# A change to a kernel

A Trainium2 kernel in raw Bass. Each change is traced through the code before it is run; then its result is given, and at the end why.

## The inputs

From the reference program:

~~~python
kernel_name = 'mk_seq_preln_d1_jaxref_r2_746ca2'
~~~

The reference program's inputs, by name, type and shape:

~~~text
L0_attn_x: float32 [8, 1024, 512]
L0_attn_w_qkv: float32 [512, 1536]
L0_attn_wo: float32 [512, 512]
L0_attn_lambda_q1: float32 [32]
L0_attn_lambda_q2: float32 [32]
L0_attn_lambda_k1: float32 [32]
L0_attn_lambda_k2: float32 [32]
L0_attn_norm_w: float32 [16, 32]
L0_ffn_fast_b: float32 [16, 16]
L0_ffn_w_fc: float32 [2048, 512]
L0_ffn_w_proj: float32 [512, 2048]
L0_ffn_u: float32 [2048, 16]
L0_ffn_v: float32 [16, 512]
L0_ffn_gate: float32 []
~~~

## The kernel

This version passes the check below. Parts that the changes do not touch are left out, as marked.

~~~python
import numpy as np
import concourse.bass as bass
from concourse import mybir
from contextlib import ExitStack
F32 = mybir.dt.float32
FR = mybir.dt.float32r
BF16 = mybir.dt.bfloat16
I32 = mybir.dt.int32
ALU = mybir.AluOpType
ACT = mybir.ActivationFunctionType
AX = mybir.AxisListType
B, S, E, H, HD = 8, 1024, 512, 16, 32
HID, RANK = 2048, 16
NP = H // 2
# ... lines 15 to 18 left out
RING, NPB = 2, 4
NPAIR = B * NP
NSLOT = 16 * NPAIR
NC = 2 * B
NB2 = B * S // 512
TILES = (0, 4, 1, 5, 2, 6, 3, 7)
PIECES = {0: (0, 0, 6), 1: (0, 6, 12), 2: (1, 0, 8), 3: (1, 8, 12), 4: (2, 0, 6), 5: (2, 6, 12)}
STG = 8
# ... lines 27 to 29 left out
def n_add(P, j, t):
    return (2 * P + j) * 7 + max(t, 1)
# ... lines 32 to 44 left out
def build(nc, x, wqkv, wo, lq1, lq2, lk1, lk2, norm_w, fast_b, w_fc, w_proj, u, v, gate, out):
    x2d = nc.dram_tensor("x2_scratch", [B * S, E], F32, kind="Internal").ap()
    qsc = nc.dram_tensor("q_scratch", [2, 4, 8, 3, 16, S], F32, kind="Internal").ap()
    ksc = nc.dram_tensor("k_scratch", [2, 4, 8, 3, 16, S], F32, kind="Internal").ap()
    vsc = nc.dram_tensor("v_scratch", [2, NP, 128, 8, 64], F32, kind="Internal").ap()
    out_rows = out.rearrange("b s e -> (b s) e")
    with ExitStack() as top:
        ps = top.enter_context(nc.psum_tensor("ps", [128, 8, 512], F32))
        def sem(name):
            return top.enter_context(nc.semaphore(name))
        def sbuf(ctx, name, shape, dt=F32):
            return ctx.enter_context(nc.sbuf_tensor(name, shape, dt))
        ident = sbuf(top, "ident", [128, 128])
        small = sbuf(top, "small", [128, 64])
# ... lines 59 to 83 stand in the diff
        on = sbuf(g1, "on", [128, E])
        oth = sbuf(g1, "oth", [128, 4, 128], FR)
        otl = sbuf(g1, "otl", [128, 4, 128], FR)
# ... lines 87 to 94 left out
        rs = sbuf(g1, "rs", [128, 16])
        ln_t = sbuf(g1, "ln_t", [128, 24])
        nmx = sbuf(g1, "nmx", [128, 28])
# ... lines 98 to 147 stand in the diff
        s_stg = [sem(f"s_stg{k}") for k in range(2)]
        s_vsg = [sem(f"s_vsg{k}") for k in range(2)]
        s_ring = [sem(f"s_ring{k}") for k in range(RING)]
# ... lines 151 to 157 stand in the diff
        s_pool, s_cst, s_wh, s_wl, s_woh, s_wol, s_lame, s_lamv = (
            sem(n) for n in ("s_pool", "s_cst", "s_wh", "s_wl", "s_woh", "s_wol", "s_lame", "s_lamv"))
        s_lnv, s_lna = sem("s_lnv"), sem("s_lna")
        s_xt, s_xth, s_xtl, s_tile, s_qh, s_ql, s_qx, s_v, s_flv, s_flp = (
            sem(n) for n in ("s_xt", "s_xth", "s_xtl", "s_tile", "s_qh", "s_ql", "s_qx", "s_v", "s_flv", "s_flp"))
        s_sc, s_exp, s_add, s_pv, s_gpe, s_gdve = (
            sem(n) for n in ("s_sc", "s_exp", "s_add", "s_pv", "s_gpe", "s_gdve"))
# ... lines 165 to 170 stand in the diff
            sem(n) for n in ("s_yt", "s_yh", "s_yl", "s_zp", "s_za", "s_zv", "s_up", "s_rb", "s_sb", "s_hh", "s_hl",
                             "s_dn", "s_dfin", "s_fo", "s_res"))
        def stage(Q):
            return stp[:, Q % STG] if Q < 16 else stg[:, Q % 2]
        def stored(e, Q):
            if Q < 16:
                e.wait_ge(s_stp[Q % STG], 48 * (Q // STG + 1))
            else:
                e.wait_ge(s_stg[Q % 2], 48 * (Q // 2 - 7))
        wqk = wqkv.rearrange("(k p) n -> p k n", p=128)
        nwr = norm_w.rearrange("(p h) d -> h d p", h=2)
        wsrc = [w_fc[i * 512:(i + 1) * 512, :].rearrange("(t p) e -> p t e", p=128) for i in range(4)] + \
               [w_proj[i * 128:(i + 1) * 128, :] for i in range(4)]
# ... lines 184 to 195 stand in the diff
            e.memset(eps5, 1e-5).then_inc(s_pool, 1)
            e.memset(eps6, 1e-6).then_inc(s_pool, 1)
            e.wait_ge(s_pool, 4)
            e.affine_select(out=ident[:], in_=ident[:], compare_op=ALU.not_equal, fill=1.0, base=0,
                            pattern=[[-1, 128]], channel_multiplier=1).then_inc(s_pool, 1)
            e.affine_select(out=ind[:], in_=ind[:], compare_op=ALU.is_ge, fill=0.0, base=0, pattern=[[-16, 8]],
                            channel_multiplier=1).then_inc(s_pool, 1)
# ... lines 203 to 214 stand in the diff
                e.wait_ge(s_xt, 4 * C)
            e.dma_start(xin[:], x_chunk(C)).then_inc(s_x, 16)
        def sync_store_qk(e, b, c, i):
            m, Q = TILES[i], (2 * b + c) * 8 + i
            sc = (qsc if m < 4 else ksc)[b % 2, m % 4]
            e.wait_ge(s_qh, Q + 1)
            e.wait_ge(s_ql, Q + 1)
            if c == 0 and b >= 2:
                last = (b - 2) * NP + 2 * (m % 4)
# ... lines 224 to 228 left out
        def sync_store_v(e, b, c, st):
            t, V = 4 * c + st, (2 * b + c) * 4 + st
            e.wait_ge(s_v, V + 1)
            if b >= 2 and t in (0, 4):
                last = (b - 1) * NP - 1
# ... lines 234 to 268 left out
        def sync_shift(e, P):
# ... lines 270 to 274 left out
            for hh in range(2):
                for c in range(2):
                    row = 64 * hh + 48 + c
# ... lines 278 to 287 stand in the diff
            b, p = divmod(X, NP)
            if d == 13:
                if X:
                    e.wait_ge(s_x2, 16 * X)
                e.dma_start(xr[:], x[b].rearrange("(d g) e -> g d e", g=32)[4 * p:4 * p + 4]).then_inc(s_xr, 16)
            if d == 16:
                e.wait_ge(s_x2v, X + 1)
                rows = x2d[b * S:(b + 1) * S, :].rearrange("(d g) e -> g d e", g=32)[4 * p:4 * p + 4]
                e.dma_start(rows, xr[:]).then_inc(s_x2, 16)
        def sync_posts(e, P, d):
# ... lines 298 to 305 stand in the diff
            e.wait_ge(s_res, 4 * n + rt + 1)
            rows = n * 512 + rt * 128
            e.dma_start(out_rows[rows:rows + 128, :], fo[:, rt, :]).then_inc(s_out[rt], 16)
        def sync_program(e):
# ... lines 310 to 329 left out
            for P in range(NPAIR):
                w, more = P // 4, 3 * P + 24 < 24 * B
                for d in range(8):
# ... lines 333 to 338 left out
                    if d in (2, 7) and P + 1 < NPAIR:
                        sync_load_v(e, P + 1, d // 7)
# ... lines 341 to 366 stand in the diff
                        sync_out(e, n - 1, rt)
                    if n + 1 < NB2:
# ... lines 369 to 378 left out
        def tile_read(e, T):
            C, i = divmod(T, 12)
            if i < 8:
                e.wait_ge(s_ql, 8 * C + i + 1)
            else:
                e.wait_ge(s_v, 4 * C + i - 7)
# ... lines 385 to 439 left out
        def pe_score(e, P, k, c):
# ... lines 441 to 449 left out
            for hh in range(2):
                rows = slice(64 * hh, 64 * hh + ROWS)
                ins = e.matmul(ps[:, 2 * c + hh, :], kst[rows, r, j, t * 128:(t + 1) * 128],
                               qst[rows, r, j, c * 512:(c + 1) * 512], start=True, stop=True)
            ins.then_inc(s_sc, 1)
        def pe_pv(e, gg):
            P, k = divmod(gg, 16)
            j, t, r, sl = k // 8, k % 8, P % RING, gg % NPB
            e.wait_ge(s_exp, n_half(gg, 1))
            if k == 0:
                e.wait_ge(s_va[r], 16 * (P // RING + 1))
            if k == 4:
                e.wait_ge(s_vb[r], 16 * (P // RING + 1))
            if t == 0:
                if P:
                    e.wait_ge(s_pt, 2 * (P - 1) + j + 1)
                else:
                    e.wait_ge(s_xtl, 12)
                if j == 0:
                    e.wait_ge(s_xtl, turned(P))
                    if P >= 2:
                        e.wait_ge(s_otl, P - 1)
                elif P:
                    e.wait_ge(s_rmln, P)
            for hh in range(2):
                for c in range(2):
                    c4 = 2 * hh + c
                    ins = e.matmul(ps[32 * c4:32 * c4 + 32, 4 + j, :], vst[:, r, t, 32 * hh:32 * hh + 32],
                                   pr[:, sl, c, hh, :], start=(t == 0), stop=(t == 7), skip_group_check=True)
            ins.then_inc(s_pv, 1)
        def pe_sum(e, X, j):
            e.wait_ge(s_add, n_add(X, j, 7))
            if j == 0:
                e.wait_ge(s_rln, 2 * X)
                e.wait_ge(s_flv, 6 * min((X + 1) // NP + 1, B) - 1)
            else:
                e.wait_ge(s_rln, 2 * X + 1)
                if X >= 2:
                    e.wait_ge(s_x2v, X - 1)
            for hh in range(2):
                for c in range(2):
                    c4 = 2 * hh + c
                    t = e.matmul(ps[32 * c4:32 * c4 + 32, 7, :], ones[:], acc[:, j, (2 * c + hh) * 512:(2 * c + hh + 1) * 512],
                                 start=True, stop=True, skip_group_check=True)
            t.then_inc(s_sum, 1)
        def pe_post(e, X, d):
# ... lines 496 to 505 left out
            if d == 7:
# ... lines 507 to 511 left out
                for kk in range(4):
                    t = e.transpose(ps[:, 4, kk * 128:(kk + 1) * 128], on[:, kk * 128:(kk + 1) * 128], ident[:])
                t.then_inc(s_tr, 1)
# ... lines 515 to 522 stand in the diff
                    for i, (o_, w_) in enumerate(((oth, woh), (oth, wol), (otl, woh))):
                        t = e.matmul(ps[:, 7, :], o_[:, kk, :], w_[:, kk, :], start=(kk == 0 and i == 0),
# ... lines 525 to 527 left out
        def pe_posts(e, P, d):
            for a in range(3, 0, -1):
                pe_post(e, P - a, 8 * (a - 1) + d)
        def pe_up(e, n, i):
            bf, uu = n % 2, n * 16 + i
# ... lines 533 to 538 stand in the diff
            for k in range(4):
                for y_ in (yh, yl):
                    e.matmul(ps[:, bk, :], tT[:, k, i * 128:(i + 1) * 128], y_[:, bf, k, :], start=(m == 0), stop=False)
# ... lines 542 to 545 left out
            e.matmul(ps[:, bk, :], w2s[:, i * 128:(i + 1) * 128], zt[:, bf, :], start=False, stop=True) \
                .then_inc(s_up, 1)
# ... lines 548 to 553 stand in the diff
                for part, h_ in enumerate((hh_, hl_)):
                    t = e.matmul(ps[:, rt, :], h_[:, uu % 3, rt * 128:(rt + 1) * 128], tP[:, i, :],
# ... lines 556 to 560 left out
        def pe_turn_rows(e, n, k):
            bk = 6 + k % 2
            e.wait_ge(s_lnv, 16 * (2 * B + n + 1))
            if k >= 2:
                e.wait_ge(s_yl, 4 * n + k - 1)
            elif n:
# ... lines 567 to 617 stand in the diff
                pe_turn(e, 0, k, k)
            for T in range(24):
# ... lines 620 to 635 left out
            for P in range(NPAIR):
                q = P % NP
                for d in range(8):
# ... lines 639 to 645 left out
                    last = 3 * P + 24 >= 24 * B
# ... lines 647 to 652 left out
                    if d in PIECES and 3 * P + 24 < 24 * B:
                        a, n0, n1 = PIECES[d]
                        T = 24 + 3 * P + a
# ... lines 656 to 661 left out
                    if q == NP - 1 and P + 1 < NPAIR:
                        if d in (2, 3):
                            pe_flag(e, P // NP + 1, d - 2)
                        if d == 4:
                            flag = load_flag(e, P // NP + 1)
                    if turn_at(P, d):
# ... lines 668 to 701 stand in the diff
                    pe_up(e, n, i)
                    if i:
# ... lines 704 to 709 stand in the diff
                        if i == 14:
# ... lines 711 to 722 left out
        def act_tile(e, T, bk):
            C, i = divmod(T, 12)
            e.wait_ge(s_tile, T + 1)
            if i < 8:
                Q = C * 8 + i
# ... lines 728 to 764 left out
        def act_post(e, X, d, half):
            if not 0 <= X < NPAIR:
                return
            if d == 1 and half == 0:
                act_sum_ln(e, X, 1)
                act_sum_exp(e, X, 1)
            if d == 2 and half == 0:
                e.wait_ge(s_ot, X + 1)
                if X:
                    e.wait_ge(s_on, X)
                e.activation(sq[:], ot[:], ACT.Square).then_inc(s_osq, 1)
            if d == 4 and half == 0:
                e.wait_ge(s_rms, X + 1)
                e.activation(sq[:], ps[:, 5, :], ACT.Ln, bias=eps6, scale=1.0 / HD).then_inc(s_rmln, 1)
            if d == 4 and half == 1:
                e.wait_ge(s_rmln, X + 1)
                e.activation(sq[:], sq[:], ACT.Exp, scale=-0.5).then_inc(s_rmex, 1)
            if d == 7 and half == 1:
                e.wait_ge(s_tr, X + 1)
                if X:
                    e.wait_ge(s_owo, X)
                e.activation(oth[:], ps[:, 4, :].rearrange("p (k n) -> p k n", k=4), ACT.Copy).then_inc(s_oth, 1)
# ... lines 787 to 805 stand in the diff
                e.wait_ge(s_up, 16 * (n - 1))
            e.activation(yh[:, n % 2, k, :], ps[:, 6 + k % 2, :], ACT.Copy).then_inc(s_yh, 1)
# ... lines 808 to 815 left out
        def scalar_program(e):
# ... lines 817 to 826 left out
            for T in range(24):
# ... lines 828 to 833 left out
                if T == 20:
                    e.wait_ge(s_wo, 16)
# ... lines 836 to 844 stand in the diff
                    if P % 4 == 0 and d == 6 and w + 3 < NC:
# ... lines 846 to 849 left out
                    if d in (1, 3, 5) and more:
# ... lines 851 to 886 stand in the diff
                    uu = n * 16 + i
                    e.wait_ge(s_up, uu + 1)
# ... lines 889 to 930 left out
        def dve_ln_step(e, C, n):
            att = C < 2 * B
            xi, xo = (xin, xin) if att else (x2[:, C % 2], xn)
            st_, mv_, ln_, rs_ = (st6, mv, ln_t, rs) if att else (st62, mv2, ln2, rs2)
            if n == 0:
                if att:
                    e.wait_ge(s_x, 16 * (C + 1))
                else:
                    f = C - 2 * B
                    e.wait_ge(s_x2l[f % 2], 16 * (f // 2 + 1))
            if n < 4:
                dve_stats(e, C, n, xi, st_)
            elif n == 4:
                dve_gather(e, C, st_, mv_)
            elif n == 6:
                dve_newton(e, C, mv_, ln_, rs_)
            elif n > 6:
                if n == 7 and C > 2 * B:
                    e.wait_ge(s_yt, 4 * (C - 2 * B))
                dve_apply(e, C, n - 7, xi, xo, mv_, rs_)
# ... lines 951 to 953 left out
        def dve_low(e, T, bk):
            C, i = divmod(T, 12)
            if i < 8:
                Q = C * 8 + i
                e.wait_ge(s_qh, Q + 1)
                e.tensor_tensor(stage(Q)[:, 1, :], ps[:, bk, :], stage(Q)[:, 0, :], ALU.subtract).then_inc(s_ql, 1)
        def dve_bound(e, T):
            C, i = divmod(T, 12)
            if i < 8:
                Q, col = C * 8 + i, (C % 2) * 8 + TILES[i]
# ... lines 964 to 1021 left out
        def dve_post(e, X, d, half):
# ... lines 1023 to 1051 left out
        def dve_posts(e, P, d, half):
            for a in range(3, 0, -1):
                dve_post(e, P - a, 8 * (a - 1) + d, half)
        def dve_sum(e, X):
# ... lines 1056 to 1088 stand in the diff
            for hh in range(2):
                e.memset(kst[64 * hh + 32:64 * hh + 64, :, :, :].bitcast(F32), 1.0).then_inc(s_cst, 1)
# ... lines 1091 to 1097 stand in the diff
            for i in range(2):
                e.tensor_tensor(lam[:, 2 * i, :], lam[:, 2 * i, :], lam[:, 2 * i + 1, :], ALU.mult).then_inc(s_lamv, 1)
# ... lines 1100 to 1136 left out
            for P in range(NPAIR):
                w, q, more = P // 4, P % NP, 3 * P + 24 < 24 * B
                for d in range(8):
                    for half in range(2):
# ... lines 1141 to 1149 left out
                        if P % 4 < 2 and w + 3 < NC:
                            for n in (rest if P % 4 else steps).get((d, half), ()):
# ... lines 1152 to 1212 stand in the diff
                    uu = n * 16 + i
                    e.wait_ge(s_rb, uu + 1)
                    if uu >= 2:
                        e.wait_ge(s_hh, uu - 1)
                    e.tensor_tensor(sb2[:, uu % 2, :], rb[:, uu % 2, :], rb[:, uu % 2, :], ALU.mult).then_inc(s_sb, 1)
# ... lines 1218 to 1223 stand in the diff
                    if i in (1, 2) and n:
                        for rt in (2 * i - 2, 2 * i - 1):
# ... lines 1226 to 1241 left out
        def dve_low_rank(e, n):
            e.wait_ge(s_za, 2 * (n + 1))
            e.tensor_tensor(zt[64:96, n % 2, :], ps[64:96, 6, :], zq[64:96, :], ALU.subtract).then_inc(s_zv, 1)
            e.tensor_copy(zt[96:128, n % 2, :], ps[96:128, 6, :]).then_inc(s_zv, 1)
        def dve_finish(e, n, rt):
# ... lines 1247 to 1252 stand in the diff
            e.tensor_tensor(fo[:, rt, :], fo[:, rt, :], x2[:, n % 2, rt, :], ALU.add).then_inc(s_res, 1)
        with nc.Block() as block:
# ... lines 1255 to 1281 left out
~~~

## The check

Each version is built for the chip and then run in the instruction-level simulator with its race detector on. The run must end, and the outputs must be finite and agree with the reference within bounds. A version can fail by a data race, a semaphore race, a deadlock, NaN or inf, wrong values, a read of memory that it has not written, or a refusal by the build. The simulator fills memory that was never written with NaN and refuses most reads of bytes that still belong to an earlier tile.

## Change 1, to the kernel above

~~~diff
--- before.py
+++ after.py
@@ -59,25 +59,64 @@
         ind = sbuf(top, "ind", [128, 8])
         scf = sbuf(top, "scf", [128, 4, 16])
         scp = sbuf(top, "scp", [128, 4, 4])
+        scq = sbuf(top, "scq", [128, 4, 4])
         eps5, eps6, neglam, gatec = small[:, 0:1], small[:, 1:2], small[:, 2:3], small[:, 3:4]
         dt_ = small[:, 8:16]
         g1 = top.enter_context(ExitStack())
         with ExitStack() as al:
-            wf = sbuf(al, "wf", [128, 3, HID])
-            ta = sbuf(al, "ta", [128, 2, HID])
+            wf = sbuf(al, "wf", [128, 2, HID])
+            ta = sbuf(al, "ta", [128, HID])
+            tt = sbuf(al, "tt", [128, HID])
+            tT = sbuf(al, "tT", [128, 4, HID], FR)
+            tP = sbuf(al, "tP", [128, 16, E], FR)
+            us = sbuf(al, "us", [128, 16, RANK])
+            fba = sbuf(al, "fba", [128, 128])
+            vrep = sbuf(al, "vrep", [128, E])
+            mv2 = sbuf(al, "mv2", [128, 4, 2])
+            st62 = sbuf(al, "st62", [128, 4, 6])
+            rs2 = sbuf(al, "rs2", [128, 16])
+            ln2 = sbuf(al, "ln2", [128, 24])
+        with ExitStack() as al:
+            w2s = sbuf(al, "w2s", [128, HID], FR)
+            zt = sbuf(al, "zt", [128, 2, 512], FR)
+            zq = sbuf(al, "zq", [128, 512], FR)
+            prow = sbuf(al, "prow", [128, E])
+            hh_ = sbuf(al, "hh_", [128, 3, 512], FR)
+            vth = sbuf(al, "vth", [128, 4, 128], FR)
+            hl_ = sbuf(al, "hl_", [128, 3, 512], FR)
+            vtl = sbuf(al, "vtl", [128, 4, 128], FR)
         wqh = sbuf(g1, "wqh", [128, 4, 3 * E], FR)
         wql = sbuf(g1, "wql", [128, 4, 3 * E], FR)
-        woh = sbuf(g1, "woh", [128, 4, E], FR)
-        wol = sbuf(g1, "wol", [128, 4, E], FR)
+        xth = sbuf(g1, "xth", [128, 2, 4, 512], FR)
+        xtl = sbuf(g1, "xtl", [128, 2, 4, 512], FR)
+        xin = sbuf(g1, "xin", [128, 4, E])
+        stg = sbuf(g1, "stg", [128, 2, 2, 512], FR)
+        vsg = sbuf(g1, "vsg", [128, 2, E])
+        with ExitStack() as al:
+            x2 = sbuf(al, "x2", [128, 2, 4, E])
+            xn = sbuf(al, "xn", [128, 4, E])
+            rb = sbuf(al, "rb", [128, 2, 512])
+            ut = sbuf(al, "ut", [128, 2, 128])
+            dg = sbuf(al, "dg", [128, 4, 128])
+            on1 = sbuf(al, "on1", [128, 128])
+            sbuf(al, "gap", [128, 128])
+            yh = sbuf(al, "yh", [128, 2, 4, 512], FR)
+            yl = sbuf(al, "yl", [128, 2, 4, 512], FR)
+            with ExitStack() as al2:
+                fbm = sbuf(al2, "fbm", [128, 8, 128])
+            sb2 = sbuf(al, "sb2", [128, 2, 512])
+            fo = sbuf(al, "fo", [128, 4, E])
+        with ExitStack() as al:
+            wst = sbuf(al, "wst", [128, 4, 3 * E])
+        with ExitStack() as al:
+            stp = sbuf(al, "stp", [128, STG, 2, 512], FR)
+        pr = sbuf(g1, "pr", [128, NPB, 2, 2, 512])
+        acc = sbuf(g1, "acc", [128, 2, 2 * S])
         qst = sbuf(g1, "qst", [128, RING, 2, S], FR)
         kst = sbuf(g1, "kst", [128, RING, 2, S], FR)
         vst = sbuf(g1, "vst", [128, RING, 8, 64])
-        acc = sbuf(g1, "acc", [128, 2, 2 * S])
-        xin = sbuf(g1, "xin", [128, 4, E])
-        xth = sbuf(g1, "xth", [128, 2, 4, 512], FR)
-        xtl = sbuf(g1, "xtl", [128, 2, 4, 512], FR)
-        stg = sbuf(g1, "stg", [128, 2, 2, 512], FR)
-        vsg = sbuf(g1, "vsg", [128, 2, E])
+        woh = sbuf(g1, "woh", [128, 4, E], FR)
+        wol = sbuf(g1, "wol", [128, 4, E], FR)
         rl = sbuf(g1, "rl", [128, 2, E])
         ot = sbuf(g1, "ot", [128, E])
         sq = sbuf(g1, "sq", [128, E])
@@ -98,50 +137,7 @@
         nfl = sbuf(g1, "nfl", [8, 8])
         fl = sbuf(g1, "fl", [1, 1], I32)
         lam = on[:, 0:4 * HD].rearrange("p (a d) -> p a d", a=4)
-        with ExitStack() as al:
-            pr = sbuf(al, "pr", [128, NPB, 2, 2, 512])
-        with ExitStack() as al:
-            wst = sbuf(al, "wst", [128, 4, 3 * E])
-        with ExitStack() as al:
-            stp = sbuf(al, "stp", [128, STG, 2, 512], FR)
         wos = acc[:, 0, :].rearrange("p (k n) -> p k n", k=4)
-        g1.close()
-        g2 = top.enter_context(ExitStack())
-        with ExitStack() as al:
-            zt = sbuf(al, "zt", [128, 2, 512], FR)
-            zq = sbuf(al, "zq", [128, 512], FR)
-            rb = sbuf(al, "rb", [128, 2, 512])
-            sb2 = sbuf(al, "sb2", [128, 2, 512])
-            hh_ = sbuf(al, "hh_", [128, 3, 512], FR)
-            hl_ = sbuf(al, "hl_", [128, 3, 512], FR)
-            fo = sbuf(al, "fo", [128, 4, E])
-        sbuf(g2, "wf_place", [128, 3, HID])
-        sbuf(g2, "ta_place", [128, 2, HID])
-        tT = sbuf(g2, "tT", [128, 4, HID], FR)
-        tP = sbuf(g2, "tP", [128, 16, E], FR)
-        w2s = sbuf(g2, "w2s", [128, HID], FR)
-        vth = sbuf(g2, "vth", [128, 4, 128], FR)
-        vtl = sbuf(g2, "vtl", [128, 4, 128], FR)
-        prow = sbuf(g2, "prow", [128, E])
-        x2 = sbuf(g2, "x2", [128, 2, 4, E])
-        xn = sbuf(g2, "xn", [128, 4, E])
-        mv2 = sbuf(g2, "mv2", [128, 4, 2])
-        st62 = sbuf(g2, "st62", [128, 4, 6])
-        rs2 = sbuf(g2, "rs2", [128, 16])
-        ln2 = sbuf(g2, "ln2", [128, 24])
-        with ExitStack() as al:
-            tt = sbuf(al, "tt", [128, 2, HID])
-            us = sbuf(al, "us", [128, 16, RANK])
-            ut = sbuf(al, "ut", [128, 2, 128])
-            fba = sbuf(al, "fba", [128, 128])
-            fbm = sbuf(al, "fbm", [128, 8, 128])
-            vrep = sbuf(al, "vrep", [128, E])
-            w2t = sbuf(al, "w2t", [128, 512], FR)
-            dg = sbuf(al, "dg", [128, 4, 128])
-            on1 = sbuf(al, "on1", [128, 128])
-        with ExitStack() as al:
-            yh = sbuf(al, "yh", [128, 2, 4, 512], FR)
-            yl = sbuf(al, "yl", [128, 2, 4, 512], FR)
         s_small, s_x, s_wo, s_xr, s_x2 = (sem(n) for n in ("s_small", "s_x", "s_wo", "s_xr", "s_x2"))
         s_w = [sem(f"s_w{k}") for k in range(4)]
         s_stp = [sem(f"s_stp{k}") for k in range(STG)]
@@ -151,7 +147,7 @@
         s_shift = [sem(f"s_shift{k}") for k in range(RING)]
         s_va = [sem(f"s_va{k}") for k in range(RING)]
         s_vb = [sem(f"s_vb{k}") for k in range(RING)]
-        s_wf = [sem(f"s_wf{k}") for k in range(3)]
+        s_wf = [sem(f"s_wf{k}") for k in range(2)]
         s_u, s_fb = sem("s_u"), sem("s_fb")
         s_x2l = [sem(f"s_x2l{k}") for k in range(2)]
         s_out = [sem(f"s_out{k}") for k in range(4)]
@@ -165,6 +161,7 @@
         s_sum, s_rln, s_rex, s_pt, s_ot, s_osq, s_rms, s_rmln, s_rmex, s_on, s_tr, s_oth, s_otl, s_owo, s_x2v = (
             sem(n) for n in ("s_sum", "s_rln", "s_rex", "s_pt", "s_ot", "s_osq", "s_rms", "s_rmln", "s_rmex", "s_on",
                              "s_tr", "s_oth", "s_otl", "s_owo", "s_x2v"))
+        s_scl, s_lru = sem("s_scl"), sem("s_lru")
         s_abs, s_tern, s_ttr, s_tt, s_w2p, s_w2a, s_w2v, s_vta, s_vtv, s_prow = (
             sem(n) for n in ("s_abs", "s_tern", "s_ttr", "s_tt", "s_w2p", "s_w2a", "s_w2v", "s_vta", "s_vtv", "s_prow"))
         s_yt, s_yh, s_yl, s_zp, s_za, s_zv, s_up, s_rb, s_sb, s_hh, s_hl, s_dn, s_dfin, s_fo, s_res = (
@@ -184,12 +181,9 @@
         fb4 = fast_b.unsqueeze(1).broadcast_to([RANK, 4, RANK])
         def x_chunk(C):
             return x[C // 2, (C % 2) * 512:(C % 2) * 512 + 512, :].rearrange("(t p) e -> p t e", p=128)
-        def wf_parts(i):
-            if i < 4:
-                return [(scf, 4 * i + t, slice(t * 512, t * 512 + 512)) for t in range(4)]
-            return [(scp, i - 4, slice(0, 2048))]
-        def n_abs(i):
-            return 4 * (i + 1) if i < 4 else 16 + i - 3
+        def wf_part(i, a):
+            sc, col = (scf, 4 * i + a) if i < 4 else (scp, i - 4)
+            return sc, col, slice(a * 512, a * 512 + 512)
         def gpsimd_program(e):
             e.memset(ident[:], 0.0).then_inc(s_pool, 1)
             e.memset(ind[:], 1.0).then_inc(s_pool, 1)
@@ -203,12 +197,11 @@
             e.wait_ge(s_pool, 6)
             e.affine_select(out=ind[:], in_=ind[:], compare_op=ALU.is_ge, fill=0.0, base=15, pattern=[[16, 8]],
                             channel_multiplier=-1).then_inc(s_pool, 1)
-            e.wait_ge(s_owo, NPAIR)
-            e.wait_ge(s_x2v, NPAIR)
-            e.wait_ge(s_otl, NPAIR)
-            e.wait_ge(s_x2, 16 * NPAIR)
+            for r in range(2):
+                e.wait_ge(s_vsg[r], 16 * 2 * NC)
             e.memset(fba[:], 0.0).then_inc(s_pool, 1)
             e.memset(vrep[:], 0.0).then_inc(s_pool, 1)
+            e.wait_ge(s_sum, 2 * NPAIR)
             e.memset(on1[:], 1.0).then_inc(s_pool, 1)
         def sync_x(e, C):
             if C:
@@ -278,10 +271,22 @@
                     e.dma_start(qst[row:row + 1, r, :, :].bitcast(F32).rearrange("o j (st i) -> o (j st) i", i=128),
                                 mh[16 * hh:16 * hh + 16, c, :].bitcast(F32)).then_inc(s_shift[r], 16)
         def sync_weights(e, i):
-            if i >= 3:
-                e.wait_ge(s_tern, i - 2)
-            dst = wf[:, i % 3, :].rearrange("p (t e) -> p t e", t=4) if i < 4 else wf[:, i % 3, :]
-            e.dma_start(dst, wsrc[i]).then_inc(s_wf[i % 3], 16)
+            if i >= 2:
+                e.wait_ge(s_tern, 4 * (i - 1))
+            else:
+                e.wait_ge(s_tile, 24 * B)
+            dst = wf[:, i % 2, :].rearrange("p (t e) -> p t e", t=4) if i < 4 else wf[:, i % 2, :]
+            e.dma_start(dst, wsrc[i]).then_inc(s_wf[i % 2], 16)
+        def sync_low_rank(e):
+            for r in range(2):
+                e.wait_ge(s_vsg[r], 16 * 2 * NC)
+            e.dma_start(us[:], u.rearrange("(t p) r -> p t r", p=128)).then_inc(s_u, 16)
+            e.wait_ge(s_pool, 9)
+            for t8 in range(8):
+                e.dma_start(fba[16 * t8:16 * t8 + 16, :].rearrange("p (q c) -> p q c", q=4)[:, :, 0:16], fb4) \
+                    .then_inc(s_fb, 16)
+            for q4 in range(4):
+                e.dma_start(vrep[32 * q4:32 * q4 + 16, :], v).then_inc(s_fb, 16)
         def sync_post(e, X, d):
             if not 0 <= X < NPAIR:
                 return
@@ -298,8 +303,12 @@
             for a in range(3, 0, -1):
                 sync_post(e, P - a, 8 * (a - 1) + d)
         def sync_rows(e, n):
+            e.wait_ge(s_x2, 16 * NP * (n // 2 + 1))
             if n >= 2:
                 e.wait_ge(s_res, 4 * (n - 1))
+            else:
+                e.wait_ge(s_pv, NSLOT)
+                e.wait_ge(s_add, n_add(NPAIR - 1, 1, 7))
             e.dma_start(x2[:, n % 2, :, :], x2d[n * 512:(n + 1) * 512, :].rearrange("(t p) e -> p t e", p=128)) \
                 .then_inc(s_x2l[n % 2], 16)
         def sync_out(e, n, rt):
@@ -341,26 +350,20 @@
                     if d == 7 and P % 4 == 3 and w + 4 < NC:
                         sync_x(e, w + 4)
                     if d == 7 and P == NPAIR - NP - 1:
-                        e.wait_ge(s_tile, 24 * B)
-                        for i in range(3):
-                            sync_weights(e, i)
+                        sync_weights(e, 0)
+                        sync_weights(e, 1)
+                    if d == 1 and P == NPAIR - NP:
+                        sync_low_rank(e)
+                    if d == 7 and NPAIR - NP <= P < NPAIR - 2:
+                        sync_weights(e, P - (NPAIR - NP) + 2)
                     sync_posts(e, P, d)
-            for d in range(24):
-                sync_posts(e, NPAIR + d // 8, d % 8)
-            e.wait_ge(s_x2, 16 * NPAIR)
-            e.wait_ge(s_otl, NPAIR)
-            e.wait_ge(s_owo, NPAIR)
-            e.dma_start(us[:], u.rearrange("(t p) r -> p t r", p=128)).then_inc(s_u, 16)
+            sync_post(e, NPAIR - 3, 16)
+            sync_post(e, NPAIR - 2, 13)
             sync_rows(e, 0)
             sync_rows(e, 1)
-            e.wait_ge(s_pool, 10)
-            for t8 in range(8):
-                e.dma_start(fba[16 * t8:16 * t8 + 16, :].rearrange("p (q c) -> p q c", q=4)[:, :, 0:16], fb4) \
-                    .then_inc(s_fb, 16)
-            for q4 in range(4):
-                e.dma_start(vrep[32 * q4:32 * q4 + 16, :], v).then_inc(s_fb, 16)
-            for i in range(3, 8):
-                sync_weights(e, i)
+            sync_post(e, NPAIR - 2, 16)
+            sync_post(e, NPAIR - 1, 13)
+            sync_post(e, NPAIR - 1, 16)
             for n in range(NB2):
                 if n:
                     for rt in range(4):
@@ -515,8 +518,10 @@
             if d in (14, 15):
                 if d == 14:
                     e.wait_ge(s_otl, X + 1)
-                    e.wait_ge(s_rln, min(2 * X + 5, 2 * NPAIR))
+                    e.wait_ge(s_rln, 2 * X + 5 if X < NPAIR - 2 else 2 * NPAIR - (X == NPAIR - 2))
                     e.wait_ge(s_wol, 1)
+                    if X == NPAIR - 1:
+                        e.wait_ge(s_yl, 4)
                     if X:
                         e.wait_ge(s_x2v, X)
                 for kk in range(2 * d - 28, 2 * d - 26):
@@ -533,6 +538,11 @@
             bk = 4 + uu % 2
             if uu >= 2:
                 e.wait_ge(s_rb, uu - 1)
+            elif uu == 0:
+                e.wait_ge(s_otl, NPAIR)
+                e.wait_ge(s_w2v, 6)
+            else:
+                e.wait_ge(s_rmln, NPAIR)
             if i == 0:
                 e.wait_ge(s_yl, 4 * (n + 1))
             m = 0
@@ -548,6 +558,11 @@
         def pe_down(e, n, i):
             uu = n * 16 + i
             e.wait_ge(s_hl, uu + 1)
+            if uu == 0:
+                e.wait_ge(s_w2v, 6)
+                e.wait_ge(s_vtv, 2)
+                e.wait_ge(s_prow, 2)
+                e.wait_ge(s_tt, 32)
             for rt in range(4):
                 if i == 0 and n:
                     e.wait_ge(s_fo, 4 * (n - 1) + rt + 1)
@@ -567,51 +582,57 @@
                 e.wait_ge(s_zv, 2 * n)
                 e.wait_ge(s_za, 2 * n)
                 e.wait_ge(s_yl, 4 * n)
+            else:
+                e.wait_ge(s_tt, 32)
+                e.wait_ge(s_rln, 2 * NPAIR)
             for st in range(4):
                 t = e.transpose(ps[:, bk, st * 128:(st + 1) * 128], xn[:, st, k * 128:(k + 1) * 128], ident[:])
             t.then_inc(s_yt, 1)
         def pe_low_rank(e, n):
             e.wait_ge(s_yl, 4 * (n + 1))
+            if n == 0:
+                e.wait_ge(s_vtv, 2)
             i = 0
             for k in range(4):
                 for y_ in (yh, yl):
                     t = e.matmul(ps[:, 6, :], vth[:, k, :], y_[:, n % 2, k, :], start=(i == 0), stop=(i == 7))
                     i += 1
             t.then_inc(s_zp, 1)
-        def pe_ternary(e, i):
-            e.wait_ge(s_tern, i + 1)
-            for m in range(4):
-                u4 = 4 * i + m
-                bk = u4 % 8
-                if u4 >= 8:
-                    e.wait_ge(s_tt, u4 - 7)
-                if i == 5 and m == 0:
-                    e.wait_ge(s_vtv, 2)
-                for k in range(4):
-                    t = e.transpose(ps[:, bk, k * 128:(k + 1) * 128],
-                                    tt[:, i % 2, (4 * m + k) * 128:(4 * m + k + 1) * 128], ident[:])
-                t.then_inc(s_ttr, 1)
-        def pe_low_rank_weights(e):
-            e.wait_ge(s_tt, 20)
+        def pe_ternary(e, i, m):
+            u4 = 4 * i + m
+            e.wait_ge(s_tern, u4 + 1)
+            if u4:
+                e.wait_ge(s_tt, u4)
+            else:
+                tile_read(e, 24 * B - 1)
+            for k in range(4):
+                t = e.transpose(ps[:, 6, k * 128:(k + 1) * 128], tt[:, (4 * m + k) * 128:(4 * m + k + 1) * 128], ident[:])
+            t.then_inc(s_ttr, 1)
+        def pe_low_rank_factors(e):
+            e.wait_ge(s_exp, 2 * NSLOT)
             e.wait_ge(s_w2v, 1)
             for g in range(2):
                 t = e.transpose(ps[:, 1, g * 128:(g + 1) * 128], us[:, 8 * g:8 * g + 8, :].rearrange("p t r -> p (t r)"),
                                 ident[:])
             t.then_inc(s_w2p, 1)
-            e.wait_ge(s_w2v, 2)
-            for n in range(4):
-                bk = 2 + n % 2
-                if n >= 2:
-                    e.wait_ge(s_w2v, 3 + n - 2)
-                for t4 in range(4):
-                    i = 4 * n + t4
-                    t = e.matmul(ps[:, bk, t4 * 128:(t4 + 1) * 128], fbm[:, i % 8, :], ut[:, i // 8, :], start=True,
-                                 stop=True)
-                t.then_inc(s_w2p, 1)
             e.wait_ge(s_fb, 16 * 12)
             for k in range(4):
-                t = e.transpose(ps[:, 4, k * 128:(k + 1) * 128], vrep[:, k * 128:(k + 1) * 128], ident[:])
+                t = e.transpose(ps[:, 0, k * 128:(k + 1) * 128], vrep[:, k * 128:(k + 1) * 128], ident[:])
             t.then_inc(s_w2p, 1)
+        def pe_low_rank_weights(e, n):
+            bk = 2 + n % 2
+            e.wait_ge(s_w2v, 2 if n < 2 else n + 1)
+            for t4 in range(4):
+                i = 4 * n + t4
+                t = e.matmul(ps[:, bk, t4 * 128:(t4 + 1) * 128], fbm[:, i % 8, :], ut[:, i // 8, :], start=True,
+                             stop=True)
+            t.then_inc(s_w2p, 1)
+        def pe_row_scales(e):
+            e.wait_ge(s_pool, 10)
+            e.wait_ge(s_prow, 1)
+            e.wait_ge(s_w2v, 2)
+            e.matmul(ps[:, 1, :], on1[:], dg[:].rearrange("p a n -> p (a n)"), start=True, stop=True) \
+                .then_inc(s_w2p, 1)
         def tensor_program(e):
             e.wait_ge(s_pool, 7)
             for k in range(4):
@@ -668,34 +689,34 @@
                         e.wait_ge(s_pt, 2 * P + (1 if d == 6 else 0))
                         pe_turn(e, *turn_at(P, d))
                     pe_posts(e, P, d)
+                    if last and d >= 6:
+                        pe_ternary(e, P - (NPAIR - NP), d - 6)
+                    if last and d < 2 and P > NPAIR - NP:
+                        pe_ternary(e, P - (NPAIR - NP) - 1, d + 2)
                     if d == 5 and P + 1 < NPAIR:
                         pe_shift(e, flag, P + 1)
                     pe_score(e, P, k + 1, 1)
                     if gg + 2 < NSLOT:
                         pe_score(e, (gg + 2) // 16, (gg + 2) % 16, 0)
-            for d in range(24):
-                if d == 0:
-                    pe_pv(e, NSLOT - 3)
-                    pe_pv(e, NSLOT - 2)
-                if d == 1:
-                    pe_pv(e, NSLOT - 1)
-                    pe_sum(e, NPAIR - 1, 1)
-                pe_posts(e, NPAIR + d // 8, d % 8)
-            e.wait_ge(s_x2v, NPAIR)
-            e.wait_ge(s_rmln, NPAIR)
-            e.wait_ge(s_pt, 2 * NPAIR)
-            for i in range(5):
-                pe_ternary(e, i)
-            pe_low_rank_weights(e)
-            for i in range(5, 8):
-                pe_ternary(e, i)
-            e.wait_ge(s_tt, 32)
-            e.wait_ge(s_prow, 1)
-            e.matmul(ps[:, 0, :], on1[:], dg[:].rearrange("p a n -> p (a n)"), start=True, stop=True) \
-                .then_inc(s_w2p, 1)
-            e.wait_ge(s_prow, 2)
+            pe_pv(e, NSLOT - 3)
+            pe_pv(e, NSLOT - 2)
+            pe_ternary(e, 7, 2)
+            pe_pv(e, NSLOT - 1)
+            pe_ternary(e, 7, 3)
+            pe_post(e, NPAIR - 2, 14)
+            pe_post(e, NPAIR - 2, 15)
+            pe_low_rank_factors(e)
+            e.wait_ge(s_x2v, NPAIR - 1)
+            pe_sum(e, NPAIR - 1, 1)
+            pe_low_rank_weights(e, 0)
+            pe_low_rank_weights(e, 1)
+            pe_row_scales(e)
+            pe_post(e, NPAIR - 1, 3)
+            pe_low_rank_weights(e, 2)
+            pe_low_rank_weights(e, 3)
             for k in range(4):
                 pe_turn_rows(e, 0, k)
+            pe_post(e, NPAIR - 1, 7)
             pe_low_rank(e, 0)
             for n in range(NB2):
                 for i in range(16):
@@ -704,6 +725,9 @@
                         pe_down(e, n, i - 1)
                     elif n:
                         pe_down(e, n - 1, 15)
+                    if n == 0 and i == 1:
+                        pe_post(e, NPAIR - 1, 14)
+                        pe_post(e, NPAIR - 1, 15)
                     if n + 1 < NB2:
                         if 10 <= i < 14:
                             pe_turn_rows(e, n + 1, i - 10)
@@ -787,19 +811,23 @@
         def act_posts(e, P, d, half):
             for a in range(3, 0, -1):
                 act_post(e, P - a, 8 * (a - 1) + d, half)
-        def act_magnitudes(e, i):
-            e.wait_ge(s_wf[i % 3], 16 * (i // 3 + 1))
-            if i >= 2:
-                e.wait_ge(s_tern, i - 1)
-            for sc, col, cs in wf_parts(i):
-                e.activation(ta[:, i % 2, cs], wf[:, i % 3, cs], ACT.Abs, accum_out=sc[:, 3, col:col + 1]) \
-                    .then_inc(s_abs, 1)
-        def act_ternary(e, i):
-            for m in range(4):
-                u4 = 4 * i + m
-                e.wait_ge(s_ttr, u4 + 1)
-                dst = tT[:, :, u4 * 128:(u4 + 1) * 128] if i < 4 else tP[:, 4 * m:4 * m + 4, (i - 4) * 128:(i - 3) * 128]
-                e.activation(dst, ps[:, u4 % 8, :].rearrange("p (k n) -> p k n", k=4), ACT.Copy).then_inc(s_tt, 1)
+        def act_magnitudes(e, i, a):
+            e.wait_ge(s_wf[i % 2], 16 * (i // 2 + 1))
+            if i:
+                e.wait_ge(s_tern, 4 * i)
+            cs = wf_part(i, a)[2]
+            total = scf[:, 3, 4 * i + a:4 * i + a + 1] if i < 4 else scq[:, i - 4, a:a + 1]
+            e.activation(ta[:, cs], wf[:, i % 2, cs], ACT.Abs, accum_out=total).then_inc(s_abs, 1)
+        def act_ternary(e, i, m):
+            u4 = 4 * i + m
+            e.wait_ge(s_ttr, u4 + 1)
+            if u4 == 0:
+                e.wait_ge(s_xtl, 4 * NC)
+            if u4 == 16:
+                stored(e, 8 * NC - 1)
+                stored(e, 8 * NC - 2)
+            dst = tT[:, :, u4 * 128:(u4 + 1) * 128] if i < 4 else tP[:, 4 * m:4 * m + 4, (i - 4) * 128:(i - 3) * 128]
+            e.activation(dst, ps[:, 6, :].rearrange("p (k n) -> p k n", k=4), ACT.Copy).then_inc(s_tt, 1)
         def act_turn_rows(e, n, k):
             e.wait_ge(s_yt, 4 * n + k + 1)
             if n >= 2 and k == 0:
@@ -836,9 +864,12 @@
                     e.activation(woh[:], wos, ACT.Copy).then_inc(s_woh, 1)
             for P in range(NPAIR):
                 w, more = P // 4, 3 * P + 24 < 24 * B
+                tile = P - (NPAIR - NP)
                 for d in range(8):
                     k = 2 * d
                     act_exp(e, P, k, 0)
+                    if d in (0, 3) and tile >= 0:
+                        act_magnitudes(e, tile, 2 if d else 0)
                     if d == 5:
                         act_sum_ln(e, P, 0)
                         act_sum_exp(e, P, 0)
@@ -851,36 +882,34 @@
                         act_tile(e, 24 + 3 * P + d // 2, 6)
                     if turn_at(P, d):
                         act_turn(e, *turn_at(P, d))
+                    if d in (2, 3) and tile >= 0:
+                        act_magnitudes(e, tile, 2 * d - 3)
                     act_posts(e, P, d, 1)
+                    if d >= 6 and tile >= 0:
+                        act_ternary(e, tile, d - 6)
+                    if d < 2 and tile >= 1:
+                        act_ternary(e, tile - 1, d + 2)
                     act_exp(e, P, k + 1, 1)
-            e.wait_ge(s_tile, 24 * B)
-            for i in range(2):
-                act_magnitudes(e, i)
-            for d in range(24):
-                for half in range(2):
-                    act_posts(e, NPAIR + d // 8, d % 8, half)
-            e.wait_ge(s_x2, 16 * NPAIR)
-            for i in range(5):
-                if i + 2 < 8:
-                    act_magnitudes(e, i + 2)
-                act_ternary(e, i)
-            for n in range(4):
-                e.wait_ge(s_w2p, n + 2)
-                if n:
-                    e.wait_ge(s_w2v, 2 + n)
-                e.activation(w2t[:], ps[:, 2 + n % 2, :], ACT.Copy).then_inc(s_w2a, 1)
-            e.wait_ge(s_w2p, 6)
-            vps = ps[:, 4, :].rearrange("p (k n) -> p k n", k=4)
+            act_ternary(e, 7, 2)
+            act_ternary(e, 7, 3)
+            act_post(e, NPAIR - 1, 1, 0)
+            e.wait_ge(s_w2p, 2)
+            e.wait_ge(s_tern, 32)
+            e.wait_ge(s_ttr, 32)
+            vps = ps[:, 0, :].rearrange("p (k n) -> p k n", k=4)
             e.activation(vth[:, :, 0:96], vps[:, :, 0:96], ACT.Copy)
             e.activation(vtl[:, :, 96:128], vps[:, :, 96:128], ACT.Copy).then_inc(s_vta, 1)
-            for i in range(5, 8):
-                if i + 2 < 8:
-                    act_magnitudes(e, i + 2)
-                act_ternary(e, i)
+            for n in range(4):
+                e.wait_ge(s_w2p, (3, 4, 6, 7)[n])
+                e.activation(w2s[:, n * 512:(n + 1) * 512], ps[:, 2 + n % 2, :], ACT.Copy).then_inc(s_w2a, 1)
+                if n == 1:
+                    act_post(e, NPAIR - 1, 2, 0)
+            act_post(e, NPAIR - 1, 4, 0)
+            act_post(e, NPAIR - 1, 4, 1)
             act_ln(e, 2 * B, mv2, ln2, rs2)
-            e.wait_ge(s_prow, 2)
             for k in range(4):
                 act_turn_rows(e, 0, k)
+            act_post(e, NPAIR - 1, 7, 1)
             act_low_rank(e, 0)
             for n in range(NB2):
                 for i in range(16):
@@ -1056,33 +1085,49 @@
             e.wait_ge(s_rex, 2 * X + 1)
             e.wait_ge(s_pv, 16 * X + 8)
             e.tensor_tensor(rl[:, 0, :], ps[:, 4, :], rl[:, 0, :], ALU.mult).then_inc(s_pt, 1)
-        def dve_ternary(e, i):
-            fc, bf = i < 4, i % 2
+        def n_scale(i):
+            return 7 * i + max(i - 4, 0)
+        def dve_ternary_scale(e, i):
+            fc, c = i < 4, n_scale(i)
             sc, c0, n = (scf, 4 * i, 4) if fc else (scp, i - 4, 1)
             cols = slice(c0, c0 + n)
-            e.wait_ge(s_abs, n_abs(i))
-            c = dve_count[0]
+            e.wait_ge(s_abs, 4 * i + 4)
+            if not fc:
+                e.tensor_reduce(scp[:, 3, cols], scq[:, i - 4, :], AX.X, ALU.add).then_inc(s_scl, 1)
+                c += 1
+                e.wait_ge(s_scl, c)
             e.tensor_scalar(sc[:, 0, cols], sc[:, 3, cols], 1.0 / (512 if fc else 2048), 1e-5, ALU.mult, ALU.max) \
-                .then_inc(s_cst, 1)
-            e.wait_ge(s_cst, c + 1)
-            e.tensor_scalar(sc[:, 1, cols], sc[:, 0, cols], 0.5, None, ALU.mult).then_inc(s_cst, 1)
-            e.tensor_scalar(sc[:, 2, cols], sc[:, 0, cols], -0.5, None, ALU.mult).then_inc(s_cst, 1)
-            e.wait_ge(s_cst, c + 3)
-            parts = wf_parts(i)
-            for _, col, cs in parts:
-                e.tensor_scalar(ta[:, bf, cs], wf[:, i % 3, cs], sc[:, 2, col:col + 1], None, ALU.is_lt) \
-                    .then_inc(s_cst, 1)
-            if i >= 2:
-                e.wait_ge(s_ttr, 4 * (i - 1))
-            for a, (_, col, cs) in enumerate(parts):
-                e.wait_ge(s_cst, c + 4 + a)
-                ins = e.scalar_tensor_tensor(out=tt[:, bf, cs], in0=wf[:, i % 3, cs], scalar=sc[:, 1, col:col + 1],
-                                             in1=ta[:, bf, cs], op0=ALU.is_gt, op1=ALU.subtract)
-            ins.then_inc(s_tern, 1)
-            dve_count[0] += 3 + len(parts)
-        dve_count = [0]
+                .then_inc(s_scl, 1)
+            e.wait_ge(s_scl, c + 1)
+            e.tensor_scalar(sc[:, 1, cols], sc[:, 0, cols], 0.5, None, ALU.mult).then_inc(s_scl, 1)
+            e.tensor_scalar(sc[:, 2, cols], sc[:, 0, cols], -0.5, None, ALU.mult).then_inc(s_scl, 1)
+            e.wait_ge(s_scl, c + 3)
+            for a in range(4):
+                _, col, cs = wf_part(i, a)
+                e.tensor_scalar(ta[:, cs], wf[:, i % 2, cs], sc[:, 2, col:col + 1], None, ALU.is_lt).then_inc(s_scl, 1)
+        def dve_ternary(e, i, a):
+            sc, col, cs = wf_part(i, a)
+            if i:
+                e.wait_ge(s_ttr, 4 * i)
+            e.wait_ge(s_scl, n_scale(i + 1) - 3 + a)
+            e.scalar_tensor_tensor(out=tt[:, cs], in0=wf[:, i % 2, cs], scalar=sc[:, 1, col:col + 1], in1=ta[:, cs],
+                                   op0=ALU.is_gt, op1=ALU.subtract).then_inc(s_tern, 1)
+        def dve_low_rank_u(e):
+            e.wait_ge(s_scl, n_scale(4))
+            e.reciprocal(scf[:, 1, :], scf[:, 0, :]).then_inc(s_lru, 1)
+            e.wait_ge(s_lru, 1)
+            e.wait_ge(s_small, 16 * 9)
+            e.tensor_scalar(scf[:, 2, :], scf[:, 1, :], gatec, None, ALU.mult).then_inc(s_lru, 1)
+            e.wait_ge(s_lru, 2)
+            e.wait_ge(s_u, 16)
+            for t in range(16):
+                ins = e.tensor_scalar(us[:, t, :], us[:, t, :], scf[:, 2, t:t + 1], None, ALU.mult)
+            ins.then_inc(s_w2v, 1)
+        def dve_low_rank_weights(e, n):
+            e.wait_ge(s_w2a, n + 1)
+            rw, cols = slice(32, 64), slice(n * 512, (n + 1) * 512)
+            e.tensor_tensor(w2s[rw, cols], ps[rw, 2 + n % 2, :], w2s[rw, cols], ALU.subtract).then_inc(s_w2v, 1)
         def vector_program(e):
-            dve_count[0] = 0
             e.memset(blk[:], 0.0).then_inc(s_cst, 1)
             e.memset(ones[:], 1.0).then_inc(s_cst, 1)
             e.memset(mx[:], 0.0).then_inc(s_cst, 1)
@@ -1091,7 +1136,6 @@
             e.wait_ge(s_cst, 1)
             for i in range(4):
                 e.memset(blk[32 * i:32 * i + 32, 32 * i:32 * i + 32], 1.0).then_inc(s_cst, 1)
-            dve_count[0] = 9
             for n in range(5):
                 dve_ln_step(e, 0, n)
             e.wait_ge(s_small, 16 * 9)
@@ -1152,61 +1196,50 @@
                                 dve_ln_step(e, w + 3, n)
                         if q == NP - 1 and P + 1 < NPAIR and (d, half) in ((1, 1), (2, 1), (3, 1)):
                             dve_flag(e, P // NP + 1, d - 1)
+                        tile = P - (NPAIR - NP)
+                        if tile >= 0 and (d, half) == (4, 0):
+                            dve_ternary_scale(e, tile)
+                        if tile >= 0 and (d, half) in ((5, 1), (6, 0)):
+                            for a in range(2):
+                                dve_ternary(e, tile, 2 * (d - 5) + a)
+                        if tile == 6 and (d, half) == (0, 0):
+                            dve_low_rank_u(e)
                         dve_add(e, P, 2 * d + half)
                         if q == NP - 1 and P + 1 < NPAIR and (d, half) == (4, 0):
                             flag = load_flag(e, P // NP + 1)
                         if P + 1 < NPAIR and (d, half) == (5, 0):
                             dve_shift(e, flag, P + 1)
-            for d in range(24):
-                for half in range(2):
-                    dve_posts(e, NPAIR + d // 8, d % 8, half)
-            e.wait_ge(s_x2, 16 * NPAIR)
-            for i in range(5):
-                dve_ternary(e, i)
-            c = dve_count[0]
-            e.reciprocal(scf[:, 1, :], scf[:, 0, :]).then_inc(s_cst, 1)
-            e.wait_ge(s_cst, c + 1)
-            e.wait_ge(s_small, 16 * 9)
-            e.tensor_scalar(scf[:, 2, :], scf[:, 1, :], gatec, None, ALU.mult).then_inc(s_cst, 1)
-            e.wait_ge(s_cst, c + 2)
-            dve_count[0] += 2
-            e.wait_ge(s_u, 16)
-            for t in range(16):
-                ins = e.tensor_scalar(us[:, t, :], us[:, t, :], scf[:, 2, t:t + 1], None, ALU.mult)
-            ins.then_inc(s_w2v, 1)
+            dve_post(e, NPAIR - 3, 16, 0)
+            dve_post(e, NPAIR - 2, 16, 0)
             e.wait_ge(s_fb, 16 * 12)
+            e.wait_ge(s_pv, NSLOT)
             for t8 in range(8):
                 e.tensor_scalar(fbm[:, t8, :], fba[:], ind[:, t8:t8 + 1], None, ALU.mult)
             e.wait_ge(s_w2p, 1)
+            e.wait_ge(s_sum, 2 * NPAIR)
             e.tensor_copy(ut[:].rearrange("p g n -> p (g n)"), ps[:, 1, 0:256]).then_inc(s_w2v, 1)
-            for n in range(4):
-                e.wait_ge(s_w2a, n + 1)
-                for q4 in range(4):
-                    rw = slice(32 * q4, 32 * q4 + 32)
-                    cols = slice(n * 512, (n + 1) * 512)
-                    if q4 == 1:
-                        ins = e.tensor_tensor(w2s[rw, cols], ps[rw, 2 + n % 2, :], w2t[rw, :], ALU.subtract)
-                    else:
-                        ins = e.tensor_copy(w2s[rw, cols], ps[rw, 2 + n % 2, :])
-                ins.then_inc(s_w2v, 1)
-            e.wait_ge(s_vta, 1)
-            low = slice(96, 128)
-            e.tensor_tensor(vth[:, :, low], ps[:, 4, :].rearrange("p (k n) -> p k n", k=4)[:, :, low], vtl[:, :, low],
-                            ALU.subtract).then_inc(s_vtv, 2)
-            for i in range(5, 8):
-                dve_ternary(e, i)
-            for n in range(5):
-                dve_ln_step(e, 2 * B, n)
             for n in range(4):
                 ins = e.tensor_scalar(dg[:, n, :], ident[:], scp[:, 0, n:n + 1], None, ALU.mult)
             ins.then_inc(s_prow, 1)
+            dve_post(e, NPAIR - 1, 1, 0)
+            e.wait_ge(s_vta, 1)
+            low = slice(96, 128)
+            e.tensor_tensor(vth[:, :, low], ps[:, 0, :].rearrange("p (k n) -> p k n", k=4)[:, :, low], vtl[:, :, low],
+                            ALU.subtract).then_inc(s_vtv, 2)
+            dve_low_rank_weights(e, 0)
+            dve_low_rank_weights(e, 1)
+            e.wait_ge(s_w2p, 5)
+            e.tensor_copy(prow[:], ps[:, 1, :]).then_inc(s_prow, 1)
+            for n in range(5):
+                dve_ln_step(e, 2 * B, n)
+            dve_low_rank_weights(e, 2)
+            dve_low_rank_weights(e, 3)
+            dve_post(e, NPAIR - 1, 4, 1)
             for n in range(6, 11):
                 dve_ln_step(e, 2 * B, n)
-            e.wait_ge(s_w2p, 7)
-            e.tensor_copy(prow[:], ps[:, 0, :]).then_inc(s_prow, 1)
-            e.wait_ge(s_prow, 2)
             for k in range(4):
                 dve_turn_rows(e, 0, k)
+            dve_post(e, NPAIR - 1, 7, 1)
             dve_low_rank(e, 0)
             for n in range(NB2):
                 for i in range(16):
@@ -1218,6 +1251,8 @@
                     e.wait_ge(s_hh, uu + 1)
                     e.tensor_tensor(hl_[:, uu % 3, :], sb2[:, uu % 2, :], hh_[:, uu % 3, :], ALU.subtract) \
                         .then_inc(s_hl, 1)
+                    if n == 0 and i == 2:
+                        dve_post(e, NPAIR - 1, 16, 0)
                     if i == 0 and n:
                         for rt in range(4):
                             dve_finish(e, n - 1, rt)
@@ -1247,6 +1282,8 @@
             e.wait_ge(s_dfin, 4 * n + rt + 1)
             if n:
                 e.wait_ge(s_out[rt], 16 * n)
+            else:
+                e.wait_ge(s_owo, NPAIR)
             e.tensor_tensor(fo[:, rt, :], ps[:, rt, :], prow[:], ALU.mult).then_inc(s_fo, 1)
         def dve_residual(e, n, rt):
             e.wait_ge(s_fo, 4 * n + rt + 1)
~~~

### Trace

1. Hunks in order.
   - Allocation: `scq` is new, and `wf`, `ta`, `tt`, `tT`, `tP`, `us` and others are overlaid on `wqh..vsg`. `w2s`, `zt`, `hh_`, `vth` and others are overlaid on `wf/ta/tt`. `x2`, `xn`, `rb`, `ut`, `dg`, `on1` lie on `pr`, `yh` on `acc`, `yl` on `qst`, and `fbm/sb2/fo` on `kst`.
   - Semaphores: `s_wf` drops to two; `s_scl` and `s_lru` are new.
   - Pool and sync: earlier `fba/vrep/on1` memsets, `sync_low_rank`, `sync_rows` waits, single post calls.
   - PE: waits in posts, `pe_up`, `pe_down` and `pe_turn_rows`; `pe_ternary` on bank 6; low-rank work on banks 0-3.
   - ACT and DVE: ternary work inside pairs 56..63; new tail order.

2. Layout, in bytes from the start of `g1`.
   - `wqh` 0-24576, `wql` -49152, `xth` -65536, `xtl` -81920, `xin` -90112, `stg` -98304, `vsg` -102400, `pr` -135168, `acc` -151552, `qst` -167936, `kst` -184320.
   - `wf` 0-16384, `ta` -24576, `tt` -32768, `tT` -65536, `tP` -98304, then `us..ln2` to 102176, all inside `vsg`.
   - `x2` is `pr` slots 0 and 1, `xn` slot 2, and `rb/ut/dg/on1` slot 3. `gap` puts `yh` at 135168, exactly `acc`, and `yl` on `qst`.
   - Peak: the old one was `g1` plus 32768 for `pr`; the new one has the same tensors plus `scq`, 64 bytes. The remaining tensors are left out, so no total can be formed.

3. Does the `wf` DMA overwrite weights in use? `sync_weights` 0 and 1 wait `s_tile` >= 192, and 24+3P reaches 192 at P=56, so all projections are complete. Load i=2 waits `s_tern` 4, i=7 waits 24: the reader of that half is finished each time. The loads on each semaphore are therefore ordered.

4. Do `tT` and `tP` land on live data? `act_ternary` at u4=0 waits `s_xtl` 64. PE reads of `wql/xth` precede `s_ttr`. At u4=16 `stored` for Q=127 and 126 waits 48*56, and Q 16..127 gives 56 stores per half. `vsg` takes 64 stores, 32 per half, so 512 equals `16 * 2 * NC`. That protects `us`, `fba`, `vrep` and, through `s_fb`, `mv2..ln2`.

5. Ternary counts.
   - `s_scl`: 7 per fc tile, 8 per proj tile. For i=0 part 0 waits 7-3=4, its own comparison. For i=4 `n_scale(5)` is 36, so part 0 waits 33: 28+1+3+1=33. For i=7, `n_scale(8)`=60, and part 3 waits 60.
   - ACT covers a=0 (d=0), 1 (d=2), 2 and 3 (d=3), giving `s_abs` 4i+4 before DVE's (4,0). `scq` is written by four `accum_out` before the reduce.
   - `ta` reuse waits `s_tern` 4i; `tt` reuse waits `s_ttr` 4i.

6. Can the loop deadlock? DVE makes parts 0 and 1 at (5,1), and PE transposes them at d=6 and 7. Parts 2 and 3 come at (6,0), used at d=0 and 1 of the next pair. ACT drains each at the same d, and PE m waits `s_tt` u4 from the preceding drain. Every wait points backwards. Bank 6 is first taken after `tile_read(191)`, `s_v` 64. Whether `pe_shift` uses bank 6 is in lines left out.

7. Are posts dropped? The visible ACT branches for X=63 are (1,0), (2,0), (4,0), (4,1), (7,1), and all are called. Sync steps 13 and 16 are called for 62 and 63, and 16 for 61. PE 14 and 15 for 61 fall in P=63. The DVE branches and part of the PE ones are left out; the calls match the chain `s_ot`, `s_on`, `s_otl`, `s_x2v`.

8. Tail, banks 0-3. `pe_low_rank_factors` waits `s_exp` 2048, so score reads are over. `s_w2p`: u 1, v 2, weights 3 and 4, row scales 5, weights 6 and 7. ACT waits (3,4,6,7) and DVE 1 and 5, which agree. Bank 1 is rewritten after `s_w2v` 2, the `ut` copy. Bank 2 for n=2 waits `s_w2v` 3, which follows both readers. `pe_down` 0 waits `s_w2v` 6, `s_vtv` 2, `s_prow` 2, closing banks 0-3.

9. Tail, banks 4-7. Post 62 needs `s_rln` 127, the first sum of pair 63. `pe_sum(63,1)` waits `s_x2v` 63, so bank 7 is free. `pe_turn_rows` waits `s_rln` 128 for bank 7 and `s_tt` 32 for bank 6. Post (63,14) waits `s_yl` 4. Does `pe_turn_rows(1,1)` overwrite bank 7 before DVE's post (63,16)? `pe_down(0,9)` has waited `s_hl` 10, and DVE issues that post at i=2. The Trainium skill states VectorE's queue is strict FIFO, so the read is behind. `pe_up` waits `s_otl` 64 and `s_rmln` 64 for banks 4 and 5.

10. Tail cycle test.
    - DVE post (62,16) needs `s_xr` from `sync_post(62,13)`, issued before `sync_rows(0)`, whose waits are `s_x2` 128, `s_pv` 1024 and `s_add` 896.
    - DVE then waits `s_sum` 128; PE gets there after `s_x2v` 63, already given.
    - ACT post 2 needs `s_ot` 64 from DVE post (63,1), placed before DVE waits on `s_vta`. PE post (63,3) needs `s_osq` 64, issued by ACT before its wait for `s_w2p` 6.
    - PE posts 14 and 15 precede `pe_up(0,2)`; DVE post 16 follows i=2 and needs `s_xr` 1024 from `sync_post(63,13)`, which precedes the sync loop. No cycle.

11. Overlaid SBUF in the tail.
    - `x2` waits last pv and last add. `fbm`, `ut`, `dg` follow `s_pv` 1024; `ut`, `dg` and `on1` follow `s_sum` 128, which is behind the last add.
    - `yh` on `acc`: ACT has waited `s_sum` 128. `yl` on `qst` follows `s_pv`.
    - `w2s`, `vth`, `vtl` follow `s_tern` 32 and `s_ttr` 32. `hl_` on `tt` follows through `s_hh`.
    - `sb2` on `fbm`: DVE waited `s_w2a` 4, behind `s_w2p` 7.

12. Values. The subtraction in `dve_low_rank_weights` uses rows 32-64 of the rounded ACT copy in place, equal to the old `w2t` form; other rows are the rounded value. `tT` gets block u4 and `tP` gets blocks 4m..4m+3 by column i-4. The x2 rows of batch n//2 wait `16 * NP * (n // 2 + 1)`, so DRAM reads follow their stores.

13. No step leads to a fault. The riskiest access is the early `x2` load into `pr` slots with pair 63's posts outstanding; the `s_pv` and `s_add` waits in `sync_rows` close it. The remaining doubt is in left-out lines: shift banks, DVE post steps and the space total. The forecast is a pass.

Verdict before the run: it passes the check (chance of passing: 80 in 100).

### Result

The version passed the check.

## Why change 1 passed

A near version deadlocked:

~~~text
DeadlockException: Deadlock detected!
simulate(): machine quiescent with 30 timeline(s) still parked — deadlock:
  core 0 I-24495: parked on SemWait { wait: SyncWait { sync_type: semaphore, id: 179, ant_name: Some("s_x2v"), wait_mode: sem_ge_imm, wait_value: Some(62), wait_reg: None }, receive_overhead_ns: 29 }
  core 0 I-38624: parked on SemWait { wait: SyncWait { sync_type: semaphore, id: 165, ant_name: Some("s_sum"), wait_mode: sem_ge_imm, wait_value: Some(128), wait_reg: None }, receive_overhead_ns: 4 }
[cut]
~~~

From that version to this one:

~~~diff
--- before.py
+++ after.py
@@ -1210,4 +1210,5 @@
                         if P + 1 < NPAIR and (d, half) == (5, 0):
                             dve_shift(e, flag, P + 1)
+            dve_post(e, NPAIR - 3, 16, 0)
             dve_post(e, NPAIR - 2, 16, 0)
             e.wait_ge(s_fb, 16 * 12)
~~~

The weak spot is the hand-written tail that replaces `for d in range(24): dve_posts(...)`. In the last pair, P = 63, `dve_posts` takes X = 61 only through step 15. Its step 16 must be called by hand: `dve_post(e, NPAIR - 3, 16, 0)`.

The body of `dve_post` is left out. `sync_post`, at d 16, waits `s_x2v` for `X + 1`, so this step supplies count 62. PE needs that count at `pe_post(e, NPAIR - 2, 14)`, through `e.wait_ge(s_x2v, X)` with X = 62. `sync_post(e, NPAIR - 3, 16)` needs it too.

The near version differs only by lacking this call. Its message shows a wait on `s_x2v` for 62; the waiter is likely PE or sync, as no engine is named. If PE stops there, `pe_sum(e, NPAIR - 1, 1)` is not reached. `s_sum` then stays short of 128, the value of the other printed wait.

DVE goes straight to X = 62's step 16, which likely needs the output product that PE holds back. The rule comes from the code and the message: a count waited for must come from an increment that does not itself depend on the waiter. The passing version issues step 16 of X = 61 first, then that of X = 62.

On a chip. No chip run of this version is shown, and a pass in the simulator leaves that open.

The trace in hindsight. The forecast was right. Step 7 comes nearest: it lists the sync call "16 for 61", but covers DVE only by "the calls match the chain", with the DVE branches left out. Step 10 starts its cycle test at DVE post (62,16), and does not test PE post (62,14) waiting for `s_x2v` 62 or the DVE call for X = 61 that supplies it. The riskiest access named in step 13, the `x2` load, is closed by its waits but is not where the near version broke. Steps 6, 7, 10 and 11 rest partly on left-out bodies: the shift bank, the post steps and the `s_sum` wait in ACT's sum step. The pass settles the doubts on the post steps, the `s_sum` wait and the space total, for the simulator and the build only.

To carry over. When a drain loop over pipelined stages is replaced by single calls, list for each engine every pair and stage that the main loop leaves unfinished, and match each cumulative semaphore count waited for in the tail to a call that is issued before anything depending on the waiter.
